# Cross-attention block followed by a top-6 routed mixture-of-experts feed-forward

A Trainium2 kernel in raw Bass, and a series of changes to it. Each change is traced through the code, then its result is given.

The kernel takes 16 batches of 256 tokens through cross-attention and then through a feed-forward layer of 64 routed experts, six per token, and a shared expert. TensorE, ScalarE and VectorE each run their own `body(b)` for b from -3 to 18: TensorE multiplies and transposes into PSUM banks, ScalarE evacuates banks and computes exponentials, VectorE computes statistics, maxima and routing. The residual stream lives in `xb`; for each batch `residual` and `out_projection` sum bias, input and projection in `bank_w`, `residual_stats` reads the sum on VectorE, and `keep_x2` copies it into `xb` on ScalarE. A second loop over `NQ` quads of pages applies the experts and adds their weighted results to `xb`. Order between engines, and between dependent instructions of one engine, comes from counted semaphores.

## The inputs

The reference program's inputs, by name, type and shape:

~~~text
x: float32 [16, 256, 128]
ctx_768: float32 [16, 64, 96]
L0_xattn_Wq: float32 [128, 128]
L0_xattn_bq: float32 [128]
L0_xattn_Wk: float32 [96, 128]
L0_xattn_bk: float32 [128]
L0_xattn_Wv: float32 [96, 128]
L0_xattn_bv: float32 [128]
L0_xattn_Wo: float32 [128, 128]
L0_xattn_bo: float32 [128]
L0_ffn_gate_w: float32 [64, 128]
L0_ffn_gate_bias: float32 [64]
L0_ffn_eg_w: float32 [64, 64, 128]
L0_ffn_eu_w: float32 [64, 64, 128]
L0_ffn_ed_w: float32 [64, 128, 64]
L0_ffn_sg_w: float32 [128, 128]
L0_ffn_su_w: float32 [128, 128]
L0_ffn_sd_w: float32 [128, 128]
~~~

## The kernel

This version passes the check below. Parts that the changes do not touch are left out, as marked.

~~~python
from contextlib import ExitStack
import numpy as np
import concourse.bass as bass
from concourse import mybir
F32 = mybir.dt.float32
BF16 = mybir.dt.bfloat16
I32 = mybir.dt.int32
U32 = mybir.dt.uint32
ALU = mybir.AluOpType
ACT = mybir.ActivationFunctionType
AX = mybir.AxisListType
P = 128
B = 16
TPB = 2
TOK = TPB * P
KV = 64
D = 128
DC = 96
NH = 16
DH = D // NH
HP = NH // 2
VW = 32
PARTS = 3
BIAS_STEPS = 1 + PARTS ** 2
RG = 4
HR = NH // RG
CHUNK = 2 * TOK
E = 64
INTER = 64
G = 8
TOPK = 6
QUAD = 4
SLOTS = 4
YS_SLOTS = 4
U = P // 2
MOST_OPENED = TOK // U
HALVES = P // U
PAGES = (2 * E + B * TOK * TOPK // U) // HALVES
SPLIT = B - 4
SPLIT_UNITS = E + SPLIT * TOK * TOPK // U
NQ = PAGES // QUAD
OLD_PAGES = SPLIT_UNITS // HALVES
NEW_PAGES = PAGES - OLD_PAGES
HELD = E // (HALVES * QUAD)
SPLIT_QUAD = SPLIT_UNITS // HALVES // QUAD
UNIT_TILES = (SPLIT_UNITS - E + P - 1) // P
CODES = HALVES * P // (HALVES * QUAD)
FILL = B * TOK * TOPK // P // B
OLD_FILLS = 1 + OLD_PAGES // FILL
FILLS = OLD_FILLS + 1 + NEW_PAGES // FILL
FIRST_SUM = (E // HALVES + FILL) // QUAD + 4
STORE_BEHIND = SLOTS + 2
FIRST_STORE = FIRST_SUM + 2 * TPB + STORE_BEHIND
GATHERS_A_QUAD = TOPK // 2
FIRST_BEAT = FIRST_SUM - 6
LANDED_AT = FIRST_SUM - 3
MOST_A_QUAD = 4
SHARED_FIRST = 2
CODES_AT = 2
SHARED_AT = FIRST_SUM - 3
SCALE = 1.0 / float(np.sqrt(DH))
EPS = 1e-5
BIG = 3.0e38
TAKEN = -1.0e38
ROUTE_STEPS = 18
PLACE_STEPS = 19
VBUFS = 3
X_PIECES = ((0, 1), (1, 2), (2, 4), (4, 8), (8, 12), (12, 16))
CTX_PIECES = ((0, 1), (1, 2), (2, 6), (6, 16))
UPFRONT = 5
MADE = 9
XN2_SLOTS = 6
A_BATCH = TPB * TOPK
SENT_A_TURN = 10
HELD_BACK = 5
def build(nc, x, ctx_cols, wq, bq, wk, bk, wv, bv, wo, bo, gate_cols, gate_bias, expert_gu, expert_d, shared_gu, shared_d, out, old_pages, new_pages, old_results, new_results):
    with ExitStack() as ctx:
        def sb(name, shape, dt=F32):
            return ctx.enter_context(nc.sbuf_tensor(name, shape, dt))
        def ps(name, cols):
            return ctx.enter_context(nc.psum_tensor(name, [P, cols], F32))
        def sem(name):
            return ctx.enter_context(nc.semaphore(name))
# ... lines 84 to 240 left out
        def line(ap):
            return ap.rearrange("(a n) -> a n", a=1)
        def col(ap):
            return ap.rearrange("(p a) -> p a", a=1)
        def pages_before(b):
            return (E if b < SPLIT else 2 * E) // HALVES + FILL * (b + 1)
        def quads_before(b):
            return pages_before(b) // QUAD
        def fills_before(b):
            if b < SPLIT:
                return 1 + (pages_before(b) - OLD_PAGES % FILL + FILL - 1) // FILL
            return OLD_FILLS + 1 + (pages_before(b) - OLD_PAGES - NEW_PAGES % FILL + FILL - 1) // FILL
        def quad_in(both, q):
            new = q >= SPLIT_QUAD
            at = q - SPLIT_QUAD if new else q
            return both[new][at:at + 1, :, :, :]
        def held(q):
            for start in (0, SPLIT_QUAD):
                if start <= q < start + HELD:
                    return HALVES * QUAD * (q - start)
            return None
        def read_before(q):
            return sum(held(i) is None for i in range(q))
        def code_of(q, half):
            n = q - HELD if q < SPLIT_QUAD else UNIT_TILES * (CODES // HALVES) + q - SPLIT_QUAD - HELD
            return codes[0:1, HALVES * n + half:HALVES * n + half + 1]
        def shared_of(q):
            b, odd = divmod(q - SHARED_AT, 2)
            b += SHARED_FIRST
            return (b, odd) if SHARED_FIRST <= b < B else (None, None)
        def on(n):
            return 0 <= n < B
        def norms(b):
            return slice(0 if on(b + 3) else TPB, 2 * TPB if on(b - 2) else TPB)
        def any_norm(b):
            return on(b + 3) or on(b - 2)
        FIRST_BODY, BODIES_END = -3, B + 3
        def filling(b):
            return 1 <= b <= 2
        block = ctx.enter_context(nc.Block())
        @block.sync
        def _(sp):
            def load_x(i):
                part = slice(TPB * X_PIECES[i][0], TPB * X_PIECES[i][1])
                sp.dma_start(xb[:, part, :], x_v[:, part, :]).then_inc(x_in[i], 16)
            def load_ctx(i):
                part = slice(CTX_PIECES[i][0], CTX_PIECES[i][1])
                sp.dma_start(ctx_t[:, part, :], ctx_cols[:, part, :]).then_inc(ctx_in[i], 16)
# ... lines 289 to 296 left out
            def prefill(k):
# ... lines 298 to 304 left out
                sp.dma_start(pages[start:start + rows * P, :].rearrange("(p r) h -> p (r h)", p=P),
                             empty[:, 0:rows, :].rearrange("p r h -> p (r h)")).then_inc(prefilled, 16)
            load_x(0)
            load_ctx(0)
# ... lines 309 to 330 left out
            def pages_complete(batches):
                for i in range(XN2_SLOTS):
                    sp.wait_ge(scattered[i], 16 * A_BATCH * ((batches - i + XN2_SLOTS - 1) // XN2_SLOTS))
            def store_results(q):
                j = q % SLOTS
                sp.wait_ge(y_ready, q + 1)
                sp.dma_start(quad_in(results_v, q).rearrange("a p g h -> (a p) g h"), y_s[j][:, :, :]).then_inc(y_out[j], 16)
            def store(b):
                sp.wait_ge(summed, TPB * (b + 1))
                sp.dma_start(out_v[:, b * TPB:(b + 1) * TPB, :], xb[:, b * TPB:(b + 1) * TPB, :]).then_inc(out_done, 16)
            stored = 0
            for q in range(NQ):
# ... lines 343 to 361 left out
        def _(pool):
            pool.memset(ident[:, :], 0.0).then_inc(zeroed, 1)
            pool.memset(head_mask[:, :], 1.0).then_inc(zeroed, 1)
            pool.wait_ge(zeroed, 2)
# ... lines 366 to 380 left out
            pool.iota(iota_e[:, :], [[1, E]], base=0, channel_multiplier=0,
                      allow_small_or_imprecise_dtypes=True).then_inc(made, 1)
            pool.iota(base2[:, :], [[U, E]], base=U, channel_multiplier=0,
                      allow_small_or_imprecise_dtypes=True).then_inc(made, 1)
            pool.iota(unit[:, :], [[P, UNIT_TILES]], base=E, channel_multiplier=1,
                      allow_small_or_imprecise_dtypes=True).then_inc(made, 1)
            for i in range(VBUFS):
                pool.memset(v_s[i][:, :, :], 0.0).then_inc(values_zeroed, 1)
# ... lines 389 to 405 left out
            def sent_by(b):
                return max(0, SENT_A_TURN * (b - 2) - HELD_BACK)
            def scatters(first, after):
                for i in range(first, after):
                    n, place = divmod(i, A_BATCH)
                    scatter(n, place // TOPK, place % TOPK)
# ... lines 412 to 450 left out
            def gather_beat(step):
                late, late_part = divmod(step, MOST_A_QUAD)
                q, part = divmod(step, GATHERS_A_QUAD)
                if LANDED_AT + late > FIRST_BEAT + q:
                    beat(LANDED_AT + late, late_part)
                else:
                    beat(FIRST_BEAT + q, (0, 2, 3)[part])
# ... lines 458 to 474 left out
        def _(act):
            for dst, src in ((wq_s, wq), (wk_s, wk)):
                act.dma_start(dst[:, :], src).then_inc(proj_in, 16)
            for dst, src in ((bq_s, bq), (bk_s, bk)):
                act.dma_start(dst[:, :], col(src)).then_inc(qk_bias_in, 16)
            act.dma_start(wo_s[:, :], wo).then_inc(out_in, 16)
            act.dma_start(bv_s[:, :], col(bv)).then_inc(out_in, 16)
            act.dma_start(bo_s[:, :], line(bo).to_broadcast([P, D])).then_inc(out_in, 16)
            act.dma_start(gb_s[:, :], line(gate_bias).to_broadcast([P, E])).then_inc(gate_in, 16)
            def copy(dst, src):
                return act.activation(dst, src, ACT.Copy)
            def transposed_x(n):
                act.wait_ge(xt_done, n + 1)
                copy(xn_t[:, :], bank_q[:, 0:TOK]).then_inc(xts_ready, 1)
            def evacuate_qk(n):
                act.wait_ge(qkv_done, n + 1)
                act.activation(q_t[n % 2][:, :], bank_q[:, 0:TOK], ACT.Identity, bias=bqs_s[:, 0:1], scale=SCALE).then_inc(q_ready, 1)
                for i in range(HR):
                    act.activation(k_exp[n % 2][:, i * KV:(i + 1) * KV], bank_q[:, TOK:TOK + KV], ACT.Identity,
                                   bias=bkm_s[:, i:i + 1], scale=mask_r[:, i:i + 1]).then_inc(kexp_ready, 1)
            def transposed_x2(n):
                act.wait_ge(x2t_done, n + 1)
                copy(x_all[:, n * TOK:(n + 1) * TOK], bank_r[:, 0:TOK]).then_inc(x2t_ready, 1)
            def exps(b):
                if b > 0:
                    act.wait_ge(pv_done, b)
                for c in range(RG):
                    act.wait_ge(chunk_done, RG * b + c + 1)
                    act.activation(p_t[:, c, :], chunk[c], ACT.Exp).then_inc(p_ready, 1)
            def copy_raw(b):
                act.wait_ge(pv_done, b + 1)
                copy(o_raw[:, :, :].rearrange("p s q -> p (s q)"), bank_o[:, :]).then_inc(raw_ready, 1)
            def transposed_o(b):
                act.wait_ge(ot_done, b + 1)
                copy(o_t[:, :], bank_o[:, 0:TOK]).then_inc(ot_ready, 1)
            def keep_x2(b):
                act.wait_ge(st2_done, TPB * (b + 1))
                copy(xb[:, TPB * b:TPB * (b + 1), :], bank_w[:, 0:TPB * D].rearrange("p (t h) -> p t h", h=D)).then_inc(x2_done, 1)
            def half_tanh(n):
                act.wait_ge(logit_done, n + 1)
                act.activation(sig[:, :, :].rearrange("p t e -> p (t e)"), bank_r[:, TOK:TOK + TPB * E], ACT.Tanh,
                               scale=0.5).then_inc(sig_ready, 1)
            def evacuate_v(n):
                if n >= VBUFS:
                    act.wait_ge(pv_done, n - VBUFS + 1)
                for h in range(2):
                    rows = slice(h * KV, (h + 1) * KV)
                    copy(v_s[n % VBUFS][rows, :, h * (DH + 1):h * (DH + 1) + DH],
                         bank_q[rows, TOK + KV:TOK + KV + D].rearrange("p (a h d) -> p a h d", h=2, d=DH)[
                             :, :, h, :]).then_inc(vblk_ready, 1)
            def normalise(n, tile, dst, side, at, done):
                act.wait_ge(nmr_done, at + 4)
                for t in range(TPB):
                    c = tile + t
                    act.activation(dst[:, t, :], xb[:, TPB * n + t, :], ACT.Identity, bias=nmr[side][:, c:c + 1],
                                   scale=rstd[side][:, c:c + 1]).then_inc(done, 1)
            def normalise_x(n, side):
                normalise(n, 0, xn, side, n - 3, xn_ready)
            def normalise_x2(n, side):
                if n >= XN2_SLOTS:
                    act.wait_ge(scattered[n % XN2_SLOTS], 16 * A_BATCH * (n // XN2_SLOTS))
                act.wait_ge(x2_done, n + 1)
                normalise(n, TPB, xn2[n % XN2_SLOTS], side, n + 2, xn2_ready)
            def copy_ranks(n):
                act.wait_ge(ranks_done, n + 1)
                act.wait_ge(placed, PLACE_STEPS * n)
                copy(ranks[:, :, :].rearrange("p a e -> p (a e)"), bank_r[:, 0:(TPB + 1) * E]).then_inc(ranks_ready, 1)
            def body(b):
                side = b % 2
                if filling(b):
                    if on(b - 3):
                        copy_ranks(b - 3)
                    if on(b - 2):
                        normalise_x2(b - 2, side)
                    transposed_x(b + 2)
                    if on(b - 2):
                        transposed_x2(b - 2)
                    copy_raw(b - 1)
                    if on(b - 2):
                        half_tanh(b - 2)
                    transposed_o(b - 1)
                    exps(b)
                    evacuate_qk(b + 2)
                else:
                    if on(b + 2):
                        transposed_x(b + 2)
                    if on(b - 1):
                        copy_raw(b - 1)
                    if on(b - 3):
                        copy_ranks(b - 3)
                    if on(b - 2):
                        normalise_x2(b - 2, side)
                    if on(b - 2):
                        transposed_x2(b - 2)
                    if on(b):
                        exps(b)
                    if on(b - 2):
                        half_tanh(b - 2)
                    if on(b + 2):
                        evacuate_qk(b + 2)
                    if on(b - 1):
                        transposed_o(b - 1)
                if on(b + 2):
                    evacuate_v(b + 2)
                if on(b - 1):
                    keep_x2(b - 1)
                if on(b + 3):
                    normalise_x(b + 3, side)
            body(FIRST_BODY)
            act.wait_ge(dve_made, 2)
            act.wait_ge(values_zeroed, VBUFS)
            body(FIRST_BODY + 1)
            for b in range(FIRST_BODY + 2, BODIES_END):
                body(b)
            def page_x(q):
                act.wait_ge(pxt_done, q + 1)
                copy(pxt[q % 2][:, :], xt_ps[q % 2]).then_inc(pxt_ready, 1)
            def page_result(q):
                j = q % SLOTS
                act.wait_ge(y_done, q + 1)
                if q >= SLOTS:
                    act.wait_ge(y_out[j], 16 * (q // SLOTS))
                copy(y_s[j][:, :, :], y_ps[q % 2][:, :].rearrange("p (g h) -> p g h", g=QUAD)).then_inc(y_ready, 1)
            upper_experts = {}
            def fetch_gu_upper(q):
# ... lines 600 to 609 left out
            def fetch_d_upper(q):
                if q >= 3:
                    act.wait_ge(y_done, q - 2)
                for g, e in enumerate(upper_experts.pop(q)):
                    copied = copy(d_now[q % 3][INTER:2 * INTER, g, :],
                                  w_d[INTER:2 * INTER, bass.ds((e + (E - 1)) % E, 1), :].rearrange("p e h -> p (e h)"))
                copied.then_inc(d_upper, 1)
# ... lines 617 to 631 left out
            def shared(b):
                act.wait_ge(sh_in, b + 1)
                if b >= 2:
                    act.wait_ge(sh_ready, b - 1)
                act.activation(sh_act[b % 2][:, :], sh_bank[b % 2][:, 0:TOK], ACT.Silu).then_inc(sh_silu, 1)
# ... lines 637 to 644 left out
        def _(dve):
# ... lines 646 to 653 left out
            for g in range(QUAD):
                if g == 0:
                    dve.tensor_copy(digits[:, :, :], digit_at[:, :, 0, :]).then_inc(digits_made, 1)
                else:
                    dve.wait_ge(digits_made, g)
                    dve.scalar_tensor_tensor(out=digits[:, :, :], in0=digit_at[:, :, g, :], scalar=float(E ** g), in1=digits[:, :, :],
                                             op0=ALU.mult, op1=ALU.add).then_inc(digits_made, 1)
            for j in range(2):
                dve.memset(h_t[j][:, :, :, :], 0.0).then_inc(h_zeroed, 1)
# ... lines 663 to 667 left out
            for u in range(2):
                dve.tensor_reduce(mask_r[:, 2 * u:2 * u + 2], head_mask[:, :].rearrange("p (r u v) -> p u v r", r=RG, u=2)[:, 1 - u, :, :],
                                  AX.X, ALU.add).then_inc(masks_made, 1)
            dve.wait_ge(masks_made, 2)
            for u in range(2):
# ... lines 673 to 677 left out
            def x_tile(i):
                return xb[:, bass.ds(i, 1), :].rearrange("p t h -> p (t h)")
            def stats(n, t, st, st_done):
                dve.bn_stats(st[:, t, :], x_tile(TPB * n + t)).then_inc(st_done, 1)
            def aggregate(st, mv, mv_done):
                for t in range(TPB):
                    dve.bn_aggr(mv[:, t, :], st[:, t, :]).then_inc(mv_done, 1)
            def maxima(b, j):
                dve.tensor_reduce(minus_max[:, j, :].rearrange("p (r u s) -> p r u s", r=RG, u=2)[:, :, :, 0:2],
                                  bank_s[:, :].rearrange("p (r t u v k) -> p r t u v k", r=RG, t=TPB, u=2, k=KV)[:, :, j, :, :, :], AX.X,
                                  ALU.max, negate=True).then_inc(mx_done, 1)
            def routing(n, fillers):
                at = {}
                def chained(name, ins):
                    at[name] = len(at) + 1
                    ins.then_inc(route, 1)
                def after(name):
                    dve.wait_ge(route, n * ROUTE_STEPS + at[name])
                def filler():
                    if fillers:
                        fillers.pop(0)()
# ... lines 699 to 741 left out
            def place_step(n, name, ins):
                places_at.setdefault(name, len(places_at) + 1)
                ins.then_inc(placed, 1)
            def after_place_step(n, name):
                dve.wait_ge(placed, PLACE_STEPS * n + places_at[name])
            nothing = lambda: None
            def find_rows(n, midway):
# ... lines 749 to 754 left out
                if n == SPLIT:
                    dve.memset(fill[:, :], 0.0).then_inc(fresh, 1)
                    dve.tensor_scalar(base2[:, :], iota_e[:, :], 1.0, float(U), ALU.add, ALU.mult).then_inc(fresh, 1)
                    dve.wait_ge(fresh, 2)
                chained("filled_to", dve.tensor_tensor(filled_to[:, :], ranks[:, TPB, :], fill[:, :], ALU.add))
# ... lines 760 to 780 left out
                experts = lambda t: t.unsqueeze(3).to_broadcast([P, TPB, TOPK, E])
                chained("is_expert", dve.tensor_tensor(
                    is_expert[:, :, :, :], iota_h[:, :].unsqueeze(1).unsqueeze(1).to_broadcast([P, TPB, TOPK, E]),
                    experts(expert_h[:, :, :]), ALU.is_equal))
                after("first")
                chained("jump", dve.scalar_tensor_tensor(out=jump[:, :], in0=first[:, :], scalar=float(U),
                                                         in1=base2[:, :], op0=ALU.mult, op1=ALU.subtract))
                chained("on", dve.scalar_tensor_tensor(out=base2[:, :], in0=opens[:, :], scalar=float(U), in1=base2[:, :],
                                                       op0=ALU.mult, op1=ALU.add))
                after("jump")
                chained("jumped", dve.scalar_tensor_tensor(out=jumped[:, :, :], in0=rank[:, :, :], scalar=float(U),
                                                           in1=both(jump), op0=ALU.is_ge, op1=ALU.mult))
                chained("move", dve.tensor_tensor(move[:, :], jump[:, :], full[:, :], ALU.mult))
                after("jumped")
                chained("row", dve.tensor_tensor(row[:, :, :], row[:, :, :], jumped[:, :, :], ALU.add))
                after("move")
                chained("base2", dve.tensor_tensor(base2[:, :], base2[:, :], move[:, :], ALU.add))
            def pick_rows(n):
                after_place_step(n, "row")
                if n > 0:
                    dve.wait_ge(place_ready, n)
                place_step(n, "pick", dve.tensor_tensor(picked[:, :, :, :], is_expert[:, :, :, :],
                                                        row[:, :, :].unsqueeze(2).to_broadcast([P, TPB, TOPK, E]), ALU.mult))
                assert len(places_at) == PLACE_STEPS
            def places_to_int(n):
                after_place_step(n, "pick")
                with nc.allow_low_precision(reason="one row of at most 2 ** 15 and zeros are exact in float32"):
                    dve.tensor_reduce(place_i[:, TPB * n:TPB * (n + 1), :], picked[:, :, :, :], AX.X, ALU.add).then_inc(place_ready, 1)
            pv = bank_o[:, :].rearrange("p (a e) -> p a e", e=VW)[:, :, 0:2 * (DH + 1)].rearrange("p a (v e) -> p a v e", e=DH + 1)
            def sum_inverse(b):
                dve.wait_ge(back_done, b + 1)
                dve.reciprocal(rsum[:, :].rearrange("p (a v) -> p a v", v=2), pv[:, :, :, DH]).then_inc(rsum_done, 1)
            def divide_by_sum(b):
                dve.wait_ge(rsum_done, b + 1)
                dve.tensor_tensor(o_s[:, :, :].rearrange("p (a v) d -> p a v d", v=2), pv[:, :, :, 0:DH],
                                  rsum[:, :].rearrange("p (a v) -> p a v", v=2).unsqueeze(3).to_broadcast([P, TPB * HP, 2, DH]),
                                  ALU.mult).then_inc(o_ready, 1)
            def residual_stats(n):
                dve.wait_ge(wo_done, n + 1)
                for t in range(TPB):
                    dve.bn_stats(st2[:, t, :], bank_w[:, t * D:(t + 1) * D]).then_inc(st2_done, 1)
            def first_stats(n, t):
                for i, (start, after) in enumerate(X_PIECES):
                    if n == start and t == 0:
                        dve.wait_ge(x_in[i], 16)
                if t == 0 and n > 0:
                    dve.wait_ge(mv1_done, TPB * n)
                stats(n, t, st1, st1_done)
            def deviations(b):
                part = norms(b)
                if on(b + 3):
                    dve.wait_ge(mv1_done, TPB * (b + 4))
                if on(b - 2):
                    dve.wait_ge(mv2_done, TPB * (b - 1))
                if b > FIRST_BODY:
                    dve.wait_ge(rstd_done, b + 3)
                dve.tensor_scalar(ve[:, part], mv[:, part, 1], EPS, None, ALU.add).then_inc(ve_done, 1)
            def shifts(b):
                part = norms(b)
                dve.wait_ge(rstd_done, b + 4)
                dve.scalar_tensor_tensor(out=nmr[b % 2][:, part], in0=mv[:, part, 0], scalar=-1.0, in1=rstd[b % 2][:, part],
                                         op0=ALU.mult, op1=ALU.mult).then_inc(nmr_done, 1)
            def both_maxima(b):
                dve.wait_ge(scores_done, b + 1)
                for j in range(TPB):
                    maxima(b, j)
            def less_max(b):
                dve.wait_ge(mxt_done, b + 1)
                for u in range(2):
                    dve.scalar_tensor_tensor(out=q_less[u][:, :], in0=bank_s[:, RG * CHUNK - TOK:], scalar=half_mask[:, u:u + 1],
                                             in1=q_t[b % 2][:, :], op0=ALU.mult, op1=ALU.add).then_inc(less_ready, 1)
            def places_first(b):
                shifts(b)
# ... lines 854 to 879 left out
            def body(b):
                if filling(b):
                    places_first(b)
                    fillers = [nothing]
                else:
                    maxima_first(b)
                    fillers = [nothing]
                if on(b + 4):
                    fillers += [nothing, lambda: first_stats(b + 4, 0), nothing, lambda: first_stats(b + 4, 1)]
                if on(b - 2):
                    routing(b - 2, fillers)
                for step in fillers:
                    step()
                if on(b - 1):
                    residual_stats(b - 1)
                if any_norm(b):
                    dve.wait_ge(nmr_done, b + 4)
                if on(b - 1):
                    dve.wait_ge(st2_done, TPB * b)
                    aggregate(st2, mv2, mv2_done)
                if on(b + 4):
                    dve.wait_ge(st1_done, TPB * (b + 5))
                    aggregate(st1, mv1, mv1_done)
                if any_norm(b + 1):
                    deviations(b + 1)
            first_stats(0, 0)
            first_stats(0, 1)
# ... lines 907 to 917 left out
            dve.scalar_tensor_tensor(out=bkm_s[:, :], in0=mask_r[:, :], scalar=bk_s[:, 0:1], in1=below[:, :],
                                     op0=ALU.mult, op1=ALU.add).then_inc(dve_made, 1)
            body(FIRST_BODY + 1)
            dve.wait_ge(out_in, 48)
            dve.tensor_scalar(bv_rep[:, :], wo_s[:, :], 0.0, bv_s[:, 0:1], ALU.mult, ALU.add).then_inc(bvrep_ready, 1)
            body(FIRST_BODY + 2)
            dve.wait_ge(bias_done, 1)
            dve.tensor_tensor(bias_s[:, :].rearrange("p (t h) -> p t h", h=D), bank_o[:, 0:TPB * D].rearrange("p (t h) -> p t h", h=D),
                              bo_s[:, :].unsqueeze(1).to_broadcast([P, TPB, D]), ALU.add).then_inc(bias_part, 1)
            dve.wait_ge(bias_part, 1)
            steps = 1
            left = bias_s
            for r in range(PARTS):
                for g in range(r, PARTS):
                    rows = slice(g * VW, (g + 1) * VW)
                    dve.tensor_copy(bias_h[rows, :], left[rows, :]).then_inc(bias_part, 1)
                    steps += 1
                dve.wait_ge(bias_part, steps)
                for g in range(r + 1, PARTS):
                    rows = slice(g * VW, (g + 1) * VW)
                    dve.tensor_tensor(bias_rest[rows, :], left[rows, :], bias_h[rows, :], ALU.subtract).then_inc(bias_part, 1)
                    steps += 1
                dve.wait_ge(bias_part, steps)
# ... lines 941 to 945 left out
            def count_units():
# ... lines 947 to 959 left out
                dve.scalar_tensor_tensor(out=unit_expert[:, :], in0=batches_by[:, :], scalar=-float(E), in1=opened_by[:, :],
                                         op0=ALU.mult, op1=ALU.add).then_inc(counted, 1)
            def keep_codes():
                dve.wait_ge(codes_done, 1)
                dve.tensor_copy(codes[:, :], bank_w[0:1, 0:(UNIT_TILES + 1) * CODES]).then_inc(codes_ready, 1)
            lower_experts = {}
            def fetch_gu_lower(q):
# ... lines 967 to 976 left out
            def fetch_d_lower(q):
                if q >= 3:
                    dve.wait_ge(y_done, q - 2)
                for g, e in enumerate(lower_experts.pop(q)):
                    copied = dve.tensor_copy(d_now[q % 3][0:INTER, g, :],
                                             w_d[0:INTER, bass.ds(e, 1), :].rearrange("p e h -> p (e h)"))
                copied.then_inc(d_lower, 1)
            def combine(n):
# ... lines 985 to 987 left out
                for k in range(TOPK):
                    if k > 0:
                        dve.wait_ge(added, (TOPK - 1) * n + k)
                    part = dve.scalar_tensor_tensor(out=xt, in0=ys[n % YS_SLOTS][:, k, :], scalar=weight[:, n, k:k + 1], in1=xt,
                                                    op0=ALU.mult, op1=ALU.add)
                    part.then_inc(added if k < TOPK - 1 else summed, 1)
            def combine_next(q):
                n, odd = divmod(q - FIRST_SUM, 2)
                if n >= 0 and not odd:
                    combine(n)
            def quad(q):
# ... lines 999 to 1001 left out
                for h in range(HALVES):
                    dve.tensor_tensor(h_t[q % 2][h * INTER:(h + 1) * INTER, :, h, :],
                                      gu_ps[q % 2][INTER:2 * INTER, :].rearrange("p (g h t) -> p g h t", g=QUAD, h=HALVES)[:, :, h, :],
                                      s_act[:, :, h, :], ALU.mult).then_inc(h_ready, 1)
                if q == 0:
                    for b in range(SHARED_FIRST):
# ... lines 1008 to 1018 left out
            def shared_product(b):
                dve.wait_ge(sh_silu, b + 1)
                if b >= 2:
                    dve.wait_ge(sh_done, b - 1)
                dve.tensor_tensor(sh_h[b % 2][:, :], sh_bank[b % 2][:, TOK:2 * TOK], sh_act[b % 2][:, :],
                                  ALU.mult).then_inc(sh_ready, 1)
            def shared_sum(b):
                dve.wait_ge(sh_done, b + 1)
                xt = xb[:, bass.ds(TPB * b, TPB), :]
                dve.tensor_tensor(xt, sh_bank[b % 2][:, 0:TOK].rearrange("p (t h) -> p t h", h=D), xt, ALU.add).then_inc(sh_added, 1)
            dve.wait_ge(route, ROUTE_STEPS * B)
            dve.wait_ge(placed, PLACE_STEPS * B)
# ... lines 1031 to 1038 left out
        def _(pe):
            def transposes(outs, ins, done):
                for o, i in zip(outs, ins):
                    k = i.shape[0]
                    last = pe.transpose(o, i, ident[0:k, 0:k])
                last.then_inc(done, 1)
            def mm(dst, w, v):
                return pe.matmul(dst, w, v, start=True, stop=True)
            def transpose_x(n):
                pe.wait_ge(xn_ready, TPB * (n + 1))
                if n > 0:
                    pe.wait_ge(q_ready, n)
                    pe.wait_ge(kexp_ready, HR * n)
                    pe.wait_ge(vblk_ready, 2 * n)
                transposes([bank_q[:, t * P:(t + 1) * P] for t in range(TPB)], [xn[:, t, :] for t in range(TPB)], xt_done)
            def project(n):
                pe.wait_ge(xts_ready, n + 1)
                if n == 0:
                    pe.wait_ge(proj_in, 48)
                for i, (start, after) in enumerate(CTX_PIECES):
                    if n == start:
                        pe.wait_ge(ctx_in[i], 16)
                mm(bank_q[:, 0:TOK], wq_s[:, :], xn_t[:, :])
                mm(bank_q[:, TOK:TOK + KV], wk_s[:, :], ctx_t[:, n, 0:KV])
                mm(bank_q[:, TOK + KV:TOK + KV + D], ctx_t[:, n, :], wv_s[:, :]).then_inc(qkv_done, 1)
            def transpose_x2(n):
                pe.wait_ge(xn2_ready, TPB * (n + 1))
                pe.wait_ge(ranks_ready, n)
                transposes([bank_r[:, t * P:(t + 1) * P] for t in range(TPB)], [xn2[n % XN2_SLOTS][:, t, :] for t in range(TPB)], x2t_done)
            def logits(n):
                pe.wait_ge(x2t_ready, n + 1)
                if n == 0:
                    pe.wait_ge(gate_in, 32)
                for t in range(TPB):
                    last = mm(bank_r[:, TOK + t * E:TOK + (t + 1) * E], x_all[:, n * TOK + t * P:n * TOK + (t + 1) * P], gw_t[:, :])
                last.then_inc(logit_done, 1)
            def count_choosers(n):
                pe.wait_ge(chosen_ready, n + 1)
# ... lines 1077 to 1079 left out
                pe.matmul(bank_r[:, 2 * E:3 * E], ones_h[:, :], chosen[:, 0, :], start=True, stop=False)
                pe.matmul(bank_r[:, 2 * E:3 * E], ones_h[:, :], chosen[:, 1, :], start=False, stop=True).then_inc(ranks_done, 1)
            def scores(b):
                pe.wait_ge(q_ready, b + 1)
                pe.wait_ge(kexp_ready, HR * (b + 1))
                if b > 0:
                    pe.wait_ge(p_ready, RG * b)
                for j in range(TPB):
                    for r in range(RG):
                        rows = slice(r * VW, (r + 1) * VW)
                        last = mm(chunk[r][:, j * TOK:(j + 1) * TOK], q_t[b % 2][rows, j * P:(j + 1) * P], k_exp[b % 2][rows, :])
                last.then_inc(scores_done, 1)
            def transpose_max(b):
                pe.wait_ge(mx_done, TPB * (b + 1))
                transposes([bank_s[:, RG * CHUNK - TOK + t * P:RG * CHUNK - TOK + (t + 1) * P] for t in range(TPB)],
                           [minus_max[:, t, :] for t in range(TPB)], mxt_done)
            def products(b, c, u):
                rows = slice(c * VW, (c + 1) * VW)
                return mm(chunk[c][:, u * TOK:(u + 1) * TOK], k_exp[b % 2][rows, u * P:(u + 1) * P], q_less[u][rows, :])
            def shifted_scores(b):
                pe.wait_ge(less_ready, 2 * b + 1)
                for c in range(RG - 1):
                    products(b, c, 0)
                pe.wait_ge(less_ready, 2 * b + 2)
                products(b, RG - 1, 0)
                for c in range(RG):
                    products(b, c, 1).then_inc(chunk_done, 1)
            def values(b):
                pe.wait_ge(p_ready, RG * (b + 1))
                pe.wait_ge(vblk_ready, 2 * (b + 1))
                if b == 0:
                    pe.wait_ge(bias_part, BIAS_STEPS)
                for a in range(HP):
                    j, half = a % RG, a // RG
                    last = mm(bank_o[j * VW:(j + 1) * VW, half * TOK:(half + 1) * TOK], v_s[b % VBUFS][:, a, :],
                              p_t[:, a // 2, (1 - a % 2) * TOK:(2 - a % 2) * TOK])
                last.then_inc(pv_done, 1)
            def transpose_back(b):
                pe.wait_ge(raw_ready, b + 1)
                transposes([bank_o[:, i * P:(i + 1) * P] for i in range(2 * TPB)],
                           [o_raw[:, i % 2, (i // 2) * P:(i // 2 + 1) * P] for i in range(2 * TPB)], back_done)
            def transpose_o(b):
                pe.wait_ge(o_ready, b + 1)
                o_flat = o_s[:, :, :].rearrange("p h d -> p (h d)")
                transposes([bank_o[:, t * P:(t + 1) * P] for t in range(TPB)],
                           [o_flat[:, t * P:(t + 1) * P] for t in range(TPB)], ot_done)
            def residual(b):
                rows = slice(0, PARTS * VW)
                if b > 0:
                    pe.wait_ge(x2_done, b)
                    pe.wait_ge(st2_done, TPB * b)
                pe.matmul(bank_w[:, 0:TPB * D], row_h[rows, :], bias_h[rows, :], start=True, stop=False)
                for t in range(TPB):
                    pe.matmul(bank_w[:, t * D:(t + 1) * D], ident[:, :], xb[:, TPB * b + t, :], start=False, stop=False)
            def out_projection(b):
                pe.wait_ge(ot_ready, b + 1)
                for t in range(TPB):
                    last = pe.matmul(bank_w[:, t * D:(t + 1) * D], o_t[:, t * P:(t + 1) * P], wo_s[:, :],
                                     start=False, stop=t == TPB - 1)
                last.then_inc(wo_done, 1)
            def filling_body(b):
                values(b - 1)
                if on(b - 3):
                    count_choosers(b - 3)
                transpose_x(b + 2)
                if on(b - 2):
                    transpose_x2(b - 2)
                    logits(b - 2)
                transpose_back(b - 1)
                transpose_max(b)
                residual(b - 1)
                transpose_o(b - 1)
                shifted_scores(b)
                out_projection(b - 1)
                project(b + 2)
                scores(b + 1)
            def body(b):
                if filling(b):
                    filling_body(b)
                    return
                if on(b - 1):
                    values(b - 1)
                if on(b + 2):
                    transpose_x(b + 2)
                if on(b - 3):
                    count_choosers(b - 3)
                if on(b - 1):
                    transpose_back(b - 1)
                if on(b):
                    transpose_max(b)
                if on(b - 2):
                    transpose_x2(b - 2)
                if on(b):
                    shifted_scores(b)
                if on(b - 2):
                    logits(b - 2)
                if on(b + 2):
                    project(b + 2)
                if on(b + 1):
                    scores(b + 1)
                if on(b - 1):
                    residual(b - 1)
                    transpose_o(b - 1)
                    out_projection(b - 1)
            pe.wait_ge(ident_made, 1)
            body(FIRST_BODY)
            body(FIRST_BODY + 1)
            pe.wait_ge(bvrep_ready, 1)
            for t in range(TPB):
                last = mm(bank_o[:, t * D:(t + 1) * D], bv_rep[:, :], wo_s[:, :])
            last.then_inc(bias_done, 1)
            pe.wait_ge(dve_made, 2)
            for b in range(FIRST_BODY + 2, BODIES_END):
                body(b)
            def page_x(q):
                j = q % SLOTS
                pe.wait_ge(page_in[j], 16 * (q // SLOTS + 1))
                transposes([xt_ps[q % 2][:, g * P:(g + 1) * P] for g in range(QUAD)], [pg[j][:, g, :] for g in range(QUAD)],
                           pxt_done)
            def gate_up(q):
# ... lines 1200 to 1204 left out
                for u in range(HALVES * QUAD):
                    g, h = divmod(u, HALVES)
                    gu = gu_now[q % 2][:, g, h, :] if first is None else w_gu[:, first + u, :]
                    last = mm(gu_ps[q % 2][:, u * U:(u + 1) * U], gu, pxt[q % 2][:, u * U:(u + 1) * U])
                last.then_inc(gu_done, 1)
            def down(q):
                pe.wait_ge(h_ready, HALVES * (q + 1))
# ... lines 1212 to 1217 left out
                for g in range(QUAD):
                    d = d_now[q % 3][:, g, :] if first is None else w_d[:, first + HALVES * g, :]
                    last = mm(y_ps[q % 2][:, g * D:(g + 1) * D], h_t[q % 2][:, g, :, :].rearrange("p h t -> p (h t)"), d)
                last.then_inc(y_done, 1)
            def shared_gate_up(b):
                cols = slice(b * TOK, (b + 1) * TOK)
# ... lines 1224 to 1228 left out
            def shared_down(b):
                pe.wait_ge(sh_ready, b + 1)
                for t in range(TPB):
                    end = mm(sh_bank[b % 2][:, t * D:(t + 1) * D], sh_h[b % 2][:, t * P:(t + 1) * P], sd_t[:, :])
                end.then_inc(sh_done, 1)
            def pack_codes():
                pe.wait_ge(counted, 2 * (UNIT_TILES + 1) + 1)
                pe.wait_ge(sh_added, SHARED_FIRST)
                pe.wait_ge(digits_made, QUAD)
                for c in range(UNIT_TILES + 1):
                    last = mm(bank_w[0:1, c * CODES:(c + 1) * CODES], unit_expert[:, c:c + 1], digits[:, :, :].rearrange("p q h -> p (q h)"))
                last.then_inc(codes_done, 1)
            pe.wait_ge(p_ready, RG * B)
            pe.wait_ge(x2_done, B)
            pe.wait_ge(st2_done, TPB * B)
            pe.wait_ge(ranks_ready, B)
            pe.wait_ge(shared_in, 32)
            pe.wait_ge(vblk_ready, 2 * B)
            for b in range(SHARED_FIRST):
                shared_gate_up(b)
            page_x(0)
            pe.wait_ge(h_zeroed, 2)
            pe.wait_ge(experts_in, 48 * B + 16)
            for q in range(NQ):
                gate_up(q)
                if q + 1 < NQ:
                    page_x(q + 1)
# ... lines 1256 to 1268 left out
INPUTS = ["x", "ctx_768", "L0_xattn_Wq", "L0_xattn_bq", "L0_xattn_Wk", "L0_xattn_bk", "L0_xattn_Wv", "L0_xattn_bv",
          "L0_xattn_Wo", "L0_xattn_bo", "L0_ffn_gate_w", "L0_ffn_gate_bias", "L0_ffn_eg_w", "L0_ffn_eu_w",
          "L0_ffn_ed_w", "L0_ffn_sg_w", "L0_ffn_su_w", "L0_ffn_sd_w"]
def kernel(**inputs):
# ... lines 1273 to 1285 left out
    for name, a in layouts.items():
        a = np.ascontiguousarray(a)
        arrays[f"in_{name}"] = a
        args.append(nc.dram_tensor(f"in_{name}", a.shape, mybir.dt.from_np(a.dtype), kind="ExternalInput").ap())
    args.append(nc.dram_tensor("out_x", (B, TOK, D), F32, kind="ExternalOutput").ap())
    args += [nc.dram_tensor(f"{age}_{what}", (n * P, D), F32, kind="Internal").ap()
# ... lines 1292 to 1295 left out
~~~

## The check

Each version is built for the chip and then run in the instruction-level simulator with its race detector on. The run must end, and the outputs must be finite and agree with the reference within bounds. A version can fail by a data race (a PSUM bank conflict among them), a semaphore race, a deadlock, NaN or inf, wrong values, a read of memory that it has not written, or a refusal by the build. The simulator fills memory that was never written with NaN and refuses most reads of bytes that still belong to an earlier tile.

## Change 1, to the kernel above

~~~diff
--- before.py
+++ after.py
@@ -508,7 +508,7 @@
                 act.wait_ge(ot_done, b + 1)
                 copy(o_t[:, :], bank_o[:, 0:TOK]).then_inc(ot_ready, 1)
             def keep_x2(b):
-                act.wait_ge(st2_done, TPB * (b + 1))
+                act.wait_ge(wo_done, b + 1)
                 copy(xb[:, TPB * b:TPB * (b + 1), :], bank_w[:, 0:TPB * D].rearrange("p (t h) -> p t h", h=D)).then_inc(x2_done, 1)
             def half_tanh(n):
                 act.wait_ge(logit_done, n + 1)
~~~

The change makes `keep_x2` wait for `wo_done` at `b + 1` instead of `st2_done` at `TPB * (b + 1)` before it copies `bank_w` into `xb`. Two things are to be checked: whether the copy in `keep_x2` and the `bn_stats` reads in `residual_stats` may touch `bank_w` with no order between them, and whether `residual` overwrites `bank_w` only after both have finished.

`out_projection(b)` ends the sum in `bank_w` and raises `wo_done`. In VectorE's `body(b + 1)`, `residual_stats(b)` waits for `wo_done` at `b + 1` and issues two `bn_stats`, one per 128 columns of `bank_w[:, 0:256]`, over all 128 partitions. With the new line `keep_x2(b)` waits for the same count and reads the same 256 columns on ScalarE. The semaphore that tells ScalarE that the statistics are finished is `st2_done`, and `keep_x2` no longer asks for it.

For batch 0, `wo_done` at 1 therefore releases both engines onto one bank. The Trainium skill's PSUM page counts two engines on one bank and quadrant as a collision even when both only read, so the copy and the `bn_stats` form a data race.

The second place is sound. `residual(b)` for `b > 0` waits for `x2_done` at `b`, one per copy, and for `st2_done` at `TPB * b`, two per batch. Its first matmul follows both readers of the previous batch, but that order comes after the colliding reads.

Verdict: it fails with a data race.

Result: the version failed with a data race.

~~~text
PsumBankConflict: PSUM bank conflict (core 0): Activation READ(bank_w) and the earlier DVE READ(bank_w) both use PSUM bank 7, partitions 0-31, and nothing orders them: the earlier instruction is DVE instruction #89 and engine Activation is only synchronized with DVE instructions through #85. Two engines may not access one 2048-byte PSUM bank within the same 32-partition quadrant at the same time, reads included and whether or not their bytes overlap (here partitions 0-127 on DVE and 0-127 on Activation): the bank is one single-ported RAM per partition and the hardware does not arbitrate. On trn2 the NEFF runs to completion and NRT reports TRAINIUM_NC_ERROR_TYPE_PSUM_COLLISION (NRT_EXEC_COMPLETED_WITH_ERR, code 1004), a colliding read can return corrupted data and a colliding Activation or DVE write is mostly dropped; measured for every pairing of a PE write, an Activation read or write and a DVE read or write in one block, clean across quadrants and across banks. Order the two with a semaphore wait, or put them on different banks. (neuron-cc's scheduler fences such pairs, in a pass concourse does not run; Tile serializes the accesses to each PSUM bank.)
[cut]
~~~

## Change 2, to the kernel above

~~~diff
--- before.py
+++ after.py
@@ -815,10 +815,13 @@
                 dve.tensor_tensor(o_s[:, :, :].rearrange("p (a v) d -> p a v d", v=2), pv[:, :, :, 0:DH],
                                   rsum[:, :].rearrange("p (a v) -> p a v", v=2).unsqueeze(3).to_broadcast([P, TPB * HP, 2, DH]),
                                   ALU.mult).then_inc(o_ready, 1)
+            def add_attention(b):
+                dve.wait_ge(wo_done, b + 1)
+                xt = xb[:, bass.ds(TPB * b, TPB), :]
+                dve.tensor_tensor(xt, bank_o[:, TOK:2 * TOK].rearrange("p (t h) -> p t h", h=D), xt, ALU.add).then_inc(x2_done, 1)
             def residual_stats(n):
-                dve.wait_ge(wo_done, n + 1)
                 for t in range(TPB):
-                    dve.bn_stats(st2[:, t, :], bank_w[:, t * D:(t + 1) * D]).then_inc(st2_done, 1)
+                    stats(n, t, st2, st2_done)
             def first_stats(n, t):
                 for i, (start, after) in enumerate(X_PIECES):
                     if n == start and t == 0:
@@ -891,6 +894,8 @@
                 for step in fillers:
                     step()
                 if on(b - 1):
+                    add_attention(b - 1)
+                    dve.wait_ge(x2_done, b)
                     residual_stats(b - 1)
                 if any_norm(b):
                     dve.wait_ge(nmr_done, b + 4)
~~~

The change adds `add_attention`, a VectorE add of `bank_o[:, TOK:2 * TOK]` into `xb` that increments `x2_done`, and takes the second statistics from `xb`. Two things are to be checked: whether `bank_o[:, TOK:2 * TOK]` holds the batch's attention output when `add_attention` reads it, and whether each count of `x2_done` stands for one finished batch given every instruction that increments it.

`out_projection` still sums into `bank_w`. The four transposes of `transpose_back(b)` cover all 512 columns of `bank_o`, and `transpose_o(b)` rewrites only columns 0 to 255. At `wo_done` the upper half therefore holds undivided head sums, which are a wrong addend.

The read is also unguarded. The next writer of the bank is `values(b + 1)`. For batch 0 that is `values(1)`, which waits for `p_ready` at 8, from `exps(1)`, and `vblk_ready` at 4, from `evacuate_v(1)`. The last matmuls that `exps(1)` needs are those of `shifted_scores(1)`, which `filling_body(1)` issues before `out_projection(0)`; `project(3)` and `scores(2)` wait only for ScalarE's counts. `values(1)` can thus write `bank_o` while `add_attention(0)` reads it on VectorE: a data race. The `x2_done` wait of `residual(1)` stands behind `values(1)`.

`x2_done` is raised by `add_attention` and by `keep_x2`, twice per batch, so VectorE's wait at 2 in `body(2)` is met by batch 0 alone. That fault concerns batch 1, and the wrong addend shows only in the outputs; the race on batch 0's read is met first.

Verdict: it fails with a data race.

Result: the version failed with a data race.

~~~text
PsumBankConflict: PSUM bank conflict (core 0): PE WRITE(bank_o) and the earlier DVE READ(bank_o) both use PSUM bank 5, partitions 0-31, and nothing orders them: the earlier instruction is DVE instruction #88 and engine PE is only synchronized with DVE instructions through #85. Two engines may not access one 2048-byte PSUM bank within the same 32-partition quadrant at the same time, reads included and whether or not their bytes overlap (here partitions 0-127 on DVE and 0-31 on PE): the bank is one single-ported RAM per partition and the hardware does not arbitrate. On trn2 the NEFF runs to completion and NRT reports TRAINIUM_NC_ERROR_TYPE_PSUM_COLLISION (NRT_EXEC_COMPLETED_WITH_ERR, code 1004), a colliding read can return corrupted data and a colliding Activation or DVE write is mostly dropped; measured for every pairing of a PE write, an Activation read or write and a DVE read or write in one block, clean across quadrants and across banks. Order the two with a semaphore wait, or put them on different banks. (neuron-cc's scheduler fences such pairs, in a pass concourse does not run; Tile serializes the accesses to each PSUM bank.)
[cut]
~~~

## Change 3, to the kernel above

~~~diff
--- before.py
+++ after.py
@@ -507,9 +507,6 @@
             def transposed_o(b):
                 act.wait_ge(ot_done, b + 1)
                 copy(o_t[:, :], bank_o[:, 0:TOK]).then_inc(ot_ready, 1)
-            def keep_x2(b):
-                act.wait_ge(st2_done, TPB * (b + 1))
-                copy(xb[:, TPB * b:TPB * (b + 1), :], bank_w[:, 0:TPB * D].rearrange("p (t h) -> p t h", h=D)).then_inc(x2_done, 1)
             def half_tanh(n):
                 act.wait_ge(logit_done, n + 1)
                 act.activation(sig[:, :, :].rearrange("p t e -> p (t e)"), bank_r[:, TOK:TOK + TPB * E], ACT.Tanh,
@@ -576,8 +573,6 @@
                         transposed_o(b - 1)
                 if on(b + 2):
                     evacuate_v(b + 2)
-                if on(b - 1):
-                    keep_x2(b - 1)
                 if on(b + 3):
                     normalise_x(b + 3, side)
             body(FIRST_BODY)
@@ -815,10 +810,13 @@
                 dve.tensor_tensor(o_s[:, :, :].rearrange("p (a v) d -> p a v d", v=2), pv[:, :, :, 0:DH],
                                   rsum[:, :].rearrange("p (a v) -> p a v", v=2).unsqueeze(3).to_broadcast([P, TPB * HP, 2, DH]),
                                   ALU.mult).then_inc(o_ready, 1)
+            def add_attention(b):
+                dve.wait_ge(wo_done, b + 1)
+                xt = xb[:, bass.ds(TPB * b, TPB), :]
+                dve.tensor_tensor(xt, bank_o[:, TOK:2 * TOK].rearrange("p (t h) -> p t h", h=D), xt, ALU.add).then_inc(x2_done, 1)
             def residual_stats(n):
-                dve.wait_ge(wo_done, n + 1)
                 for t in range(TPB):
-                    dve.bn_stats(st2[:, t, :], bank_w[:, t * D:(t + 1) * D]).then_inc(st2_done, 1)
+                    stats(n, t, st2, st2_done)
             def first_stats(n, t):
                 for i, (start, after) in enumerate(X_PIECES):
                     if n == start and t == 0:
@@ -891,6 +889,8 @@
                 for step in fillers:
                     step()
                 if on(b - 1):
+                    add_attention(b - 1)
+                    dve.wait_ge(x2_done, b)
                     residual_stats(b - 1)
                 if any_norm(b):
                     dve.wait_ge(nmr_done, b + 4)
@@ -1109,6 +1109,8 @@
                 pe.wait_ge(vblk_ready, 2 * (b + 1))
                 if b == 0:
                     pe.wait_ge(bias_part, BIAS_STEPS)
+                else:
+                    pe.wait_ge(x2_done, b)
                 for a in range(HP):
                     j, half = a % RG, a // RG
                     last = mm(bank_o[j * VW:(j + 1) * VW, half * TOK:(half + 1) * TOK], v_s[b % VBUFS][:, a, :],
@@ -1123,18 +1125,12 @@
                 o_flat = o_s[:, :, :].rearrange("p h d -> p (h d)")
                 transposes([bank_o[:, t * P:(t + 1) * P] for t in range(TPB)],
                            [o_flat[:, t * P:(t + 1) * P] for t in range(TPB)], ot_done)
-            def residual(b):
-                rows = slice(0, PARTS * VW)
-                if b > 0:
-                    pe.wait_ge(x2_done, b)
-                    pe.wait_ge(st2_done, TPB * b)
-                pe.matmul(bank_w[:, 0:TPB * D], row_h[rows, :], bias_h[rows, :], start=True, stop=False)
-                for t in range(TPB):
-                    pe.matmul(bank_w[:, t * D:(t + 1) * D], ident[:, :], xb[:, TPB * b + t, :], start=False, stop=False)
             def out_projection(b):
                 pe.wait_ge(ot_ready, b + 1)
+                rows = slice(0, PARTS * VW)
+                pe.matmul(bank_o[:, TOK:TOK + TPB * D], row_h[rows, :], bias_h[rows, :], start=True, stop=False)
                 for t in range(TPB):
-                    last = pe.matmul(bank_w[:, t * D:(t + 1) * D], o_t[:, t * P:(t + 1) * P], wo_s[:, :],
+                    last = pe.matmul(bank_o[:, TOK + t * D:TOK + (t + 1) * D], o_t[:, t * P:(t + 1) * P], wo_s[:, :],
                                      start=False, stop=t == TPB - 1)
                 last.then_inc(wo_done, 1)
             def filling_body(b):
@@ -1147,7 +1143,6 @@
                     logits(b - 2)
                 transpose_back(b - 1)
                 transpose_max(b)
-                residual(b - 1)
                 transpose_o(b - 1)
                 shifted_scores(b)
                 out_projection(b - 1)
@@ -1178,7 +1173,6 @@
                 if on(b + 1):
                     scores(b + 1)
                 if on(b - 1):
-                    residual(b - 1)
                     transpose_o(b - 1)
                     out_projection(b - 1)
             pe.wait_ge(ident_made, 1)
@@ -1240,7 +1234,6 @@
                 last.then_inc(codes_done, 1)
             pe.wait_ge(p_ready, RG * B)
             pe.wait_ge(x2_done, B)
-            pe.wait_ge(st2_done, TPB * B)
             pe.wait_ge(ranks_ready, B)
             pe.wait_ge(shared_in, 32)
             pe.wait_ge(vblk_ready, 2 * B)
~~~

The change accumulates bias and output projection in the upper half of `bank_o`, adds them to `xb` on VectorE in `add_attention`, and removes `residual` and `keep_x2`. Two things are to be checked: whether `bank_o[:, TOK:2 * TOK]` is free from `out_projection`'s first matmul until `add_attention` has read it, and whether the `x2_done` wait in `values` can always be met.

`divide_by_sum(b)` reads both halves of `bank_o` and raises `o_ready`. `transpose_o(b)` waits for it and writes only columns 0 to 255, which `transposed_o` copies before raising `ot_ready`. `out_projection(b)` waits for `ot_ready` at `b + 1`, so no reader of the bank is left when its `start=True` bias matmul begins. By the Trainium skill's PSUM page that matmul clears the bank's written bits, not its data, and sets those of its own 256 columns, so the two `start=False` matmuls add. The next writer, `values(b + 1)`, waits for `x2_done` at `b + 1`, which `add_attention(b)` raises when its read is complete.

`x2_done` now has one source, `add_attention`, with one increment per batch. `add_attention(b - 1)` waits for `wo_done` at `b`, raised by `out_projection(b - 1)` in TensorE's `body(b)`. `values(b)` opens TensorE's `body(b + 1)`, so the matmuls it depends on stand ahead of it in the queue and no circle closes. VectorE's wait at `b` follows the increment of `add_attention(b - 1)`, and 16 batches give the final wait its `B` = 16.

Verdict: it passes the check.

Result: the version passed the check.

## Change 4, on top of change 3

~~~diff
--- before.py
+++ after.py
@@ -507,6 +507,9 @@
             def transposed_o(b):
                 act.wait_ge(ot_done, b + 1)
                 copy(o_t[:, :], bank_o[:, 0:TOK]).then_inc(ot_ready, 1)
+            def keep_x2(b):
+                act.wait_ge(wo_done, b + 1)
+                copy(xb[:, TPB * b:TPB * (b + 1), :], bank_o[:, TOK:2 * TOK].rearrange("p (t h) -> p t h", h=D)).then_inc(x2_done, 1)
             def half_tanh(n):
                 act.wait_ge(logit_done, n + 1)
                 act.activation(sig[:, :, :].rearrange("p t e -> p (t e)"), bank_r[:, TOK:TOK + TPB * E], ACT.Tanh,
@@ -530,7 +533,6 @@
             def normalise_x2(n, side):
                 if n >= XN2_SLOTS:
                     act.wait_ge(scattered[n % XN2_SLOTS], 16 * A_BATCH * (n // XN2_SLOTS))
-                act.wait_ge(x2_done, n + 1)
                 normalise(n, TPB, xn2[n % XN2_SLOTS], side, n + 2, xn2_ready)
             def copy_ranks(n):
                 act.wait_ge(ranks_done, n + 1)
~~~

The change adds a definition of `keep_x2` that copies the upper half of `bank_o` into `xb`, and drops the `x2_done` wait from `normalise_x2`. Two things are to be checked: whether `x2_done` still rises exactly once per batch with `keep_x2` defined, and whether the `nmr_done` wait orders `normalise_x2`'s reads of `xb` after `add_attention`'s write.

In the version it starts from, ScalarE's `body` goes from `evacuate_v(b + 2)` straight to `normalise_x(b + 3, side)` and holds no call of `keep_x2`. A function that is defined but not called issues no instruction, so neither its copy nor its `.then_inc(x2_done, 1)` reaches the queue. `add_attention` is the one source of `x2_done`, called once for each of 16 batches. The waits at `b` in `values`, at `b` on VectorE and at `B` = 16 on TensorE meet those counts.

`normalise_x2(n)` passes `n + 2` as `at`, so `normalise` waits for `nmr_done` at `n + 6`. `shifts(b)` raises `nmr_done` once per body from -3 on, which VectorE's own `dve.wait_ge(nmr_done, b + 4)` confirms, so count `n + 6` belongs to `shifts(n + 2)`. `add_attention(n)` runs one body earlier, in `body(n + 1)`, and there `dve.wait_ge(x2_done, b)` holds VectorE until count `n + 1`, when the write of `xb` is complete. `shifts(n + 2)` is issued behind that wait. For batch 0, `nmr_done` at 6 follows `x2_done` at 1, so ScalarE reads a finished `xb`.

Verdict: it passes the check.

Result: the version passed the check.

## Change 5, to the kernel above

~~~diff
--- before.py
+++ after.py
@@ -533,7 +533,6 @@
             def normalise_x2(n, side):
                 if n >= XN2_SLOTS:
                     act.wait_ge(scattered[n % XN2_SLOTS], 16 * A_BATCH * (n // XN2_SLOTS))
-                act.wait_ge(x2_done, n + 1)
                 normalise(n, TPB, xn2[n % XN2_SLOTS], side, n + 2, xn2_ready)
             def copy_ranks(n):
                 act.wait_ge(ranks_done, n + 1)
~~~

The change removes the wait for `x2_done` at `n + 1` from `normalise_x2`, which reads `xb` on ScalarE. Two things are to be checked: whether the order of `keep_x2` and `normalise_x2` on ScalarE is enough for the read of `xb` to see the finished write, and whether `nmr_done` reaches `n + 6` only after `keep_x2(n)` has completed.

`keep_x2(0)` is issued in ScalarE's `body(1)` and writes `xb[:, 0:2, :]`. Behind it come the two activations of `normalise_x(4)`, and `body(2)` then opens with `normalise_x2(0)`, which reads the same rows. The Trainium skill's ScalarE page lets back-to-back ACTIVATEs overlap by about 93 ns, so a place in the queue is not completion. The increment that marks the copy complete is `x2_done`, and no call in ScalarE's `body` now waits for it.

`normalise_x2(0)` still waits for `nmr_done` at 6, raised by `shifts(2)` on VectorE. VectorE's `body(1)` issues `residual_stats(0)`, whose `st2_done` increments are what start `keep_x2(0)`, and it goes on to `aggregate`, `deviations(2)` and then `shifts(2)` without ever waiting for `x2_done`. The count 6 therefore says that the statistics are finished and nothing about the copy. TensorE's `residual(1)` does wait for `x2_done` at 1, but ScalarE waits for nothing behind it before this read.

The two activations between may give the copy time to land on a chip, yet no semaphore orders write and read, which is a data race on `xb`.

Verdict: it fails with a data race.

Result: the version failed with a data race.

~~~text
RaceCondition: Single-core race (core 0)
READ(xb) without proper synchronization with prior op WRITE(xb) which is Activation instruction #59, but this READ is only synchronized with Activation instructions through #47.
Prior Instruction I-2274 : ACT Activation wait:S[st2_done]>=2 out=[dt.float32@xb_set:[[4096, 128], [1, 256]]] in=[dt.float32@bank_w_set:[[512, 128], [1, 256]], 0, 1, 0] func=ActivationFunctionType.Copy  update:S[x2_done]++1
Current Instruction I-2279 : ACT Activation wait:S[nmr_done]>=6 out=[dt.float32@xn2_0_set:[[256, 128], [1, 128]]] in=[dt.float32@xb_set:[[4096, 128], [1, 128]], dt.float32@nmr0_set+2:[[4, 128], [1, 1]], dt.float32@rstd0_set+2:[[4, 128], [1, 1]], 0] func=ActivationFunctionType.Identity  update:S[xn2_ready]++1
~~~
